# A change to a kernel

A Trainium2 kernel in raw Bass. Each change is traced through the code before it is run; then its result is given, and at the end why.

## The inputs

From the reference program:

~~~python
kernel_name = 'mk_decoder_postln_d1_seqx_r8_5469e0'
~~~

The reference program's inputs, by name, type and shape:

~~~text
x: float32 [16, 64, 512]
ctx_4096: float32 [16, 64, 512]
L0_attn_Wq: float32 [512, 512]
L0_attn_Wk: float32 [512, 128]
L0_attn_Wv: float32 [512, 128]
L0_attn_Wo: float32 [512, 512]
L0_xattn_Wq: float32 [512, 64]
L0_xattn_Wkv: float32 [1024, 64]
L0_xattn_Wout: float32 [64, 512]
L0_xattn_b_out: float32 [64]
L0_xattn_g: float32 [1, 64, 1]
L0_ffn_gate_w: float32 [16, 512]
L0_ffn_bias: float32 [16]
L0_ffn_Wg: float32 [16, 256, 512]
L0_ffn_Wu: float32 [16, 256, 512]
L0_ffn_Wd: float32 [16, 512, 256]
L0_ffn_Sg: float32 [256, 512]
L0_ffn_Su: float32 [256, 512]
L0_ffn_Sd: float32 [512, 256]
~~~

## The kernel

This version passes the check below. Parts that the changes do not touch are left out, as marked.

~~~python
from contextlib import ExitStack
import concourse.bass as bass
import concourse.mybir as mybir
import numpy as np
F32, F16, BF16, U32 = mybir.dt.float32, mybir.dt.float16, mybir.dt.bfloat16, mybir.dt.uint32
ALU = mybir.AluOpType
ACT = mybir.ActivationFunctionType
AX = mybir.AxisListType
B, S, H = 16, 64, 512
PAIRS = B // 2
HC = H // 128
NHQ, NHKV, D = 32, 8, 16
REP = NHQ // NHKV
NKV = NHKV * D
XH, XD = 8, 64
E, TOPK, I = 16, 4, 256
EPS = 1e-5
WS = 64.0
NEG = -1e30
# ... lines 20 to 24 left out
def due(count):
    return not isinstance(count, int) or count > 0
def decoder_layer(nc, d):
    ctx = ExitStack()
    with ctx:
        def sb(name, shape, dt=F32):
            return ctx.enter_context(nc.sbuf_tensor(name, shape, dt))
        pairs_stack = ExitStack()
        def sb_pairs(name, shape, dt=F32):
            return pairs_stack.enter_context(nc.sbuf_tensor(name, shape, dt))
        def sem(name):
            return ctx.enter_context(nc.semaphore(name))
        ident = sb("ident", [128, 128])
        eps = sb("eps", [128, 1])
        gbias = sb("gbias", [128, E])
# ... lines 40 to 44 left out
        before = sb("before", [128, E, E])
        rope = sb_pairs("rope", [128, 2, 16])
        kmask = sb_pairs("kmask", [128, NHKV])
        mask_q = sb_pairs("mask_q", [128, 128], BF16)
        mask_k = sb_pairs("mask_k", [128, NHKV, S], BF16)
        onesbd = sb_pairs("onesbd", [128, 128])
        wqkv_h = sb_pairs("wqkv_h", [128, HC, 768], F16)
        wqkv_l = sb_pairs("wqkv_l", [128, HC, 768], F16)
        wo = sb_pairs("wo", [128, REP, H])
        xwq_h = sb_pairs("xwq_h", [128, H], F16)
        xwq_l = sb_pairs("xwq_l", [128, H], F16)
        xwk_h = sb_pairs("xwk_h", [128, H], F16)
        xwk_l = sb_pairs("xwk_l", [128, H], F16)
        wv_in = sb_pairs("wv_in", [XD, XH, XD])
        wout_in = sb_pairs("wout_in", [XD, XH, XD])
        pbd = sb_pairs("pbd", [128, XH, 2, XD])
        pmean = sb_pairs("pmean", [128, XH])
        xvec = sb_pairs("xvec", [128, 2 + XD])
        bmean = sb_pairs("bmean", [128, 1])
        bc = sb_pairs("bc", [128, 1])
        pause = sb_pairs("pause", [128, 1])
        gw_in = sb_pairs("gw_in", [128, HC, E])
        gw_h = sb_pairs("gw_h", [128, HC, E], F16)
        gw_l = sb_pairs("gw_l", [128, HC, E], F16)
# ... lines 69 to 105 left out
        mask_q_in = prob[:].rearrange("p b g m -> p (b g m)")[:, 0:128]
        mask_k_in = prob[:, 1, 0:NHKV, :]
        zero = sb_pairs("zero", [128, H])
        w_in = k_t[:].rearrange("p b t c -> p (b t c)")[:, 0:HC * 768].rearrange("p (c n) -> p c n", c=HC)
        xw_in = x_q[:].rearrange("p b t c -> p (b t c)")[:, 0:2 * H].rearrange("p (c n) -> p c n", c=2)
# ... lines 111 to 123 left out
        pf = ctx.enter_context(nc.psum_tensor("pf", [128, 512], F32))
        pk = ctx.enter_context(nc.psum_tensor("pk", [128, 1024], F32))
        px = ctx.enter_context(nc.psum_tensor("px", [128, 1024], F32))
# ... lines 127 to 133 stand in the diff
        s_qkt, s_qts, s_kbd, s_sc = (sem(n) for n in ("s_qkt", "s_qts", "s_kbd", "s_sc"))
        s_amax, s_asub, s_aexp, s_asum, s_arec = (sem(n) for n in ("s_amax", "s_asub", "s_aexp", "s_asum", "s_arec"))
        s_anorm, s_pt, s_pts, s_pv, s_ot, s_wo = (sem(n) for n in ("s_anorm", "s_pt", "s_pts", "s_pv", "s_ot", "s_wo"))
        s_ln1, s_rs1 = sem("s_ln1"), sem("s_rs1")
        s_ch, s_cl, s_x1h, s_x1l = (sem(n) for n in ("s_ch", "s_cl", "s_x1h", "s_x1l"))
        s_kmm, s_kmax, s_kneg, s_kexp, s_ktr, s_kts = (sem(n) for n in ("s_kmm", "s_kmax", "s_kneg", "s_kexp", "s_ktr", "s_kts"))
        s_kx, s_kxs, s_m, s_krec, s_mts = (sem(n) for n in ("s_kx", "s_kxs", "s_m", "s_krec", "s_mts"))
        s_qmm, s_qmax, s_qsub, s_qexp, s_qsum, s_qrec = (sem(n) for n in ("s_qmm", "s_qmax", "s_qsub", "s_qexp", "s_qsum", "s_qrec"))
        s_qnorm, s_qtr, s_xq = (sem(n) for n in ("s_qnorm", "s_qtr", "s_xq"))
        s_fin, s_oc, s_osq, s_var, s_vln, s_rst = (sem(n) for n in ("s_fin", "s_oc", "s_osq", "s_var", "s_vln", "s_rst"))
        s_ln2, s_rs2, s_x2st, s_x2t, s_xfh, s_xfl, s_gate, s_score = (
            sem(n) for n in ("s_ln2", "s_rs2", "s_x2st", "s_x2t", "s_xfh", "s_xfl", "s_gate", "s_score"))
        s_y2 = sem("s_y2")
        s_zero, s_ldsh, s_x2w = sem("s_zero"), sem("s_ldsh"), sem("s_x2w")
        s_out = [sem(f"s_out{i}") for i in range(4)]
# ... lines 149 to 176 stand in the diff
                def load_xt(j):
                    if due(j):
                        sp.wait_ge(s_xl, j)
                    sp.dma_start(xt_st[:], d["xt"][bass.ds(j, 1)].rearrange("o p c t -> (o p) c t")).then_inc(s_ld_xt, 16)
                def load_x(j):
                    if due(4 * j - 3):
                        sp.wait_ge(s_ln1, 4 * j - 3)
                    sp.dma_start(x_st[:], d["x"][bass.ds(j, 1)].rearrange("o p h -> (o p) h")).then_inc(s_ld_x, 16)
                def load_c(j):
                    if due(2 * j):
                        sp.wait_ge(s_cl, 2 * j)
                    sp.dma_start(ctx_st[:], d["ctx"][bass.ds(j, 1)].rearrange("o p h -> (o p) h")).then_inc(s_ld_c, 16)
                def load_ct(j):
# ... lines 190 to 227 stand in the diff
                store_x2(PAIRS - 1)
                sp.wait_ge(s_zero, 16)
            @block.tensor
            def _(pe):
                def qkv(j):
                    pe.wait_ge(s_xh, j + 1)
                    pe.wait_ge(s_xl, j + 1)
# ... lines 235 to 238 left out
                    parts = [(xt_h, wqkv_h), (xt_h, wqkv_l), (xt_l, wqkv_h)]
                    for lo, n in ((0, 512), (512, 256)):
                        for i, (x, w) in enumerate(parts):
                            for c in range(HC):
# ... lines 243 to 245 left out
                def turn_qk(j):
# ... lines 247 to 253 left out
                def scores(j, b):
# ... lines 255 to 265 left out
                PT_BANK = [1024, 0, 512, 1024]
                def turn_prob(j, t):
# ... lines 268 to 273 left out
                    for g in range(2):
                        gp = 2 * half + g
                        for rp in range(2):
                            lo = PT_BANK[t] + 256 * g + 128 * rp
                            mm = pe.transpose(pa[:, lo:lo + 128],
# ... lines 279 to 281 left out
                def weigh_values(j):
# ... lines 283 to 289 left out
                def out_proj(j):
                    pe.wait_ge(s_ot, j + 1)
                    for r in range(REP):
# ... lines 293 to 307 stand in the diff
                        pe.wait_ge(s_cl, 2 * j + b + 1)
                    if due(8 * j + u):
                        pe.wait_ge(s_kexp, 8 * j + u)
                    pe.matmul(pk[:, 0:512], xwk_h[:, 128 * dt:128 * dt + 128], cs[:, b, :], start=True, stop=False)
                    pe.matmul(pk[:, 0:512], xwk_l[:, 128 * dt:128 * dt + 128], cs[:, b, :], start=False,
                              stop=True).then_inc(s_kmm, 1)
                def k_turn(j, u):
                    pe.wait_ge(s_kexp, 8 * j + u + 1)
                    if due(8 * j + u):
                        pe.wait_ge(s_kts, 8 * j + u)
                    for t in range(4):
                        mm = pe.transpose(pk[:, 512 + 128 * t:640 + 128 * t], k_e[:, u % 2, 128 * t:128 * t + 128], ident[:])
                    mm.then_inc(s_ktr, 1)
                def k_contract(j):
# ... lines 322 to 328 stand in the diff
                                           start=(t == 0), stop=(t == 3))
# ... lines 330 to 335 stand in the diff
                                       pbd[:, h].rearrange("p b o -> p (b o)"), start=True, stop=True)
                    mm.then_inc(s_m, 1)
                def q_product(j, u):
                    b, nt = u // 4, u % 4
                    if nt == 0:
                        pe.wait_ge(s_x1l, 2 * j + b + 1)
                    if due(8 * j + u):
                        pe.wait_ge(s_qsub, 8 * j + u)
                    pe.matmul(px[:, 0:512], xs[:, b, 128 * nt:128 * nt + 128], xwq_h[:], start=True, stop=False)
                    pe.matmul(px[:, 0:512], xs[:, b, 128 * nt:128 * nt + 128], xwq_l[:], start=False,
                              stop=True).then_inc(s_qmm, 1)
                def q_turn(j, u):
                    pe.wait_ge(s_qnorm, 8 * j + u + 1)
                    if due(8 * j + u):
                        pe.wait_ge(s_xq, 8 * j + u)
# ... lines 351 to 358 stand in the diff
                            mm = pe.matmul(pf[64 * b:64 * b + 64, :], m_t[:, t, b, :], x_q[:, b, t, :],
                                           start=(t == 0), stop=(t == 3))
                    mm.then_inc(s_fin, 1)
                def variance(j):
                    pe.wait_ge(s_osq, j + 1)
                    pe.matmul(pf[:], onesbd[:], osq[:], start=True, stop=True).then_inc(s_var, 1)
                def turn_x2(j):
                    pe.wait_ge(s_ln2, 4 * j + 4)
                    pe.wait_ge(s_vln, j + 1)
                    for c in range(HC):
                        mm = pe.transpose(pf[:, 128 * c:128 * c + 128], x2_st[:, 128 * c:128 * c + 128], ident[:])
                    mm.then_inc(s_x2t, 1)
                def gate(j):
                    pe.wait_ge(s_xfl, j + 1)
                    pe.wait_ge(s_xfh, j + 1)
                    parts = [(xf_h, gw_h), (xf_h, gw_l), (xf_l, gw_h), (xf_l, gw_l)]
                    for i, (x, w) in enumerate(parts):
                        for c in range(HC):
# ... lines 377 to 404 stand in the diff
                                turn_qk(j + 1)
                            if u == 3:
                                scores(j + 1, 0)
                            if u == 4:
                                scores(j + 1, 1)
                            if u == 5:
                                turn_prob(j + 1, 0)
                                turn_prob(j + 1, 1)
                            if u == 6:
                                turn_prob(j + 1, 2)
                                turn_prob(j + 1, 3)
                            if u == 7:
                                weigh_values(j + 1)
                        if prev:
                            if u == 6:
# ... lines 420 to 426 stand in the diff
                    for b in range(2):
                        mm = pe.matmul(pf[64 * b:64 * b + 64, 64 * h:64 * h + 64], wv_in[:, h, :], wout_in[:, h, :],
# ... lines 429 to 437 stand in the diff
                    act.wait_ge(s_ld_xt, 16 * (j + 1))
                    if due(j):
                        act.wait_ge(s_qkv, j)
                    act.activation(xt_h[:], xt_st[:], ACT.Copy).then_inc(s_xh, 1)
                def values(j):
# ... lines 443 to 445 left out
                    for b in range(2):
                        for g in range(2):
                            act.activation(vbd[64 * g:64 * g + 64, b, :, g, :],
                                           pa[64 * b:64 * b + 64, 640:768].rearrange("p (a g d) -> p a g d", a=4, g=2)[:, :, g, :],
                                           ACT.Copy, scale=1 / WS).then_inc(s_vbd, 1)
                def q_out(j):
                    act.wait_ge(s_qkt, j + 1)
                    if due(2 * j):
                        act.wait_ge(s_sc, 2 * j)
                    act.activation(q_t[:].rearrange("p b r q -> p r b q"),
                                   pa[:, 1024:1536].rearrange("p (r b q) -> p r b q", r=REP, b=2), ACT.Copy).then_inc(s_qts, 1)
                def a_exp(j, b):
                    act.wait_ge(s_asub, 2 * j + b + 1)
                    act.activation(prob[:, b], prob[:, b], ACT.Exp, scale=D ** -0.5).then_inc(s_aexp, 1)
                PT_BANK = [1024, 0, 512, 1024]
                def prob_out(j, t):
# ... lines 462 to 468 left out
                def o_out(j):
                    act.wait_ge(s_pv, j + 1)
                    if due(j):
                        act.wait_ge(s_wo, j)
                    act.activation(o_t[:].rearrange("p r b q -> p b r q"),
                                   pa[:, 0:512].rearrange("p (b r q) -> p b r q", r=REP, b=2), ACT.Copy).then_inc(s_ot, 1)
                def root1(j):
                    act.wait_ge(s_ln1, 4 * j + 3)
                    act.activation(ln1[:], mv1[:, 1:2], ACT.Ln, bias=eps[:]).then_inc(s_rs1, 1)
                    act.wait_ge(s_rs1, 2 * j + 1)
                    act.activation(rstd1[:], ln1[:], ACT.Exp, scale=-0.5).then_inc(s_rs1, 1)
                def split_c(j, b):
                    act.wait_ge(s_ld_c, 16 * (j + 1))
                    if due(8 * j - 4 + 4 * b):
                        act.wait_ge(s_kmm, 8 * j - 4 + 4 * b)
                    act.activation(cs[64 * b:64 * b + 64, b, :], ctx_st[64 * b:64 * b + 64, :], ACT.Copy).then_inc(s_ch, 1)
                def split_x1(j, b):
                    act.wait_ge(s_ln1, 4 * j + 4)
                    if due(8 * j - 4 + 4 * b):
                        act.wait_ge(s_qmm, 8 * j - 4 + 4 * b)
                    act.activation(xs[64 * b:64 * b + 64, b, :],
                                   xres[64 * b:64 * b + 64, bass.ds(j, 1), :].rearrange("p o h -> p (o h)"),
                                   ACT.Copy).then_inc(s_x1h, 1)
                def k_exp(j, u):
# ... lines 493 to 509 left out
                def kx_out(j):
                    act.wait_ge(s_kx, j + 1)
                    if due(j):
                        act.wait_ge(s_m, j)
                    act.activation(kx[:], pf[:], ACT.Copy).then_inc(s_kxs, 1)
# ... lines 515 to 532 left out
                def root_o(j):
                    act.wait_ge(s_var, j + 1)
                    act.activation(ort[:], pf[:], ACT.Ln, bias=eps[:]).then_inc(s_vln, 1)
                    act.wait_ge(s_vln, j + 1)
                    act.activation(ort[:], ort[:], ACT.Exp, scale=-0.5).then_inc(s_rst, 1)
                def root2(j):
# ... lines 539 to 541 left out
                    act.activation(rstd2[:], ln2[:], ACT.Exp, scale=-0.5).then_inc(s_rs2, 1)
                def x2t_hi(j):
                    act.wait_ge(s_x2t, j + 1)
                    act.activation(xf_h[:, bass.ds(j, 1)].rearrange("p o c t -> p (o c t)"), pf[:], ACT.Copy).then_inc(s_xfh, 1)
                def score_out(j):
# ... lines 547 to 593 stand in the diff
                            if u == 5:
                                root2(j - 1)
                            if u == 6:
# ... lines 597 to 603 stand in the diff
                                q_out(j + 1)
                            if u in (3, 4):
                                a_exp(j + 1, u - 3)
# ... lines 607 to 625 stand in the diff
                    dve.wait_ge(s_qkv, j + 1)
                    if due(j):
# ... lines 628 to 630 left out
                    dve.tensor_tensor(qk_cos[:].rearrange("p a b c -> p a (b c)"), qk.rearrange("p a b c -> p a (b c)"),
                                      rope[:, 0, :].unsqueeze(1).to_broadcast([128, n, 16]), ALU.mult).then_inc(s_rope, 1)
                    for half in range(2):
                        dve.tensor_tensor(qk_sin[:, :, half, :], qk[:, :, 1 - half, :],
                                          rope[:, 1, 8 * half:8 * half + 8].unsqueeze(1).to_broadcast([128, n, 8]),
                                          ALU.mult).then_inc(s_rope, 1)
                    dve.wait_ge(s_rope, 4 * j + 3)
                    dve.tensor_tensor(qk_cos[:], qk_cos[:], qk_sin[:], ALU.add).then_inc(s_rope, 1)
                def key_blocks(j):
                    dve.wait_ge(s_qkt, j + 1)
                    if due(2 * j):
                        dve.wait_ge(s_sc, 2 * j)
                    dve.tensor_tensor(kbd[:],
                                      pa[:, 768:896].rearrange("p (b m) -> p b m", b=2).unsqueeze(2).to_broadcast([128, 2, NHKV, S]),
                                      kmask[:].unsqueeze(1).unsqueeze(3).to_broadcast([128, 2, NHKV, S]), ALU.mult).then_inc(s_kbd, 1)
                def a_softmax(j, b):
# ... lines 647 to 654 left out
                def a_total(j, b):
# ... lines 656 to 661 left out
                def norm1_stats(j):
# ... lines 663 to 670 left out
                def norm1(j):
                    dve.wait_ge(s_rs1, 2 * j + 2)
                    dve.tensor_scalar(xres[:, bass.ds(j, 1), :].rearrange("p o h -> p (o h)"), y1[:], mv1[:, 0:1], rstd1[:],
                                      ALU.subtract, ALU.mult).then_inc(s_ln1, 1)
                def k_max(j, u):
                    dve.wait_ge(s_kmm, 8 * j + u + 1)
                    if due(8 * j - 7 + u):
                        dve.wait_ge(s_kexp, 8 * j - 7 + u)
                    dve.tensor_reduce(kmx[:, u:u + 1], pk[:, 0:512], AX.X, ALU.min).then_inc(s_kmax, 1)
# ... lines 680 to 696 left out
                def k_sums(j):
                    dve.wait_ge(s_kexp, 8 * j + 8)
                    if due(j):
                        dve.wait_ge(s_mts, j)
                    dve.reciprocal(krec[:], ksum[:]).then_inc(s_krec, 1)
                def m_out(j):
# ... lines 703 to 710 left out
                def norm2_stats(j):
                    dve.wait_ge(s_rst, j + 1)
                    dve.scalar_tensor_tensor(y2[:], oc[:], xvec[:, 1:2], ort[:], ALU.mult, ALU.mult).then_inc(s_ln2, 1)
                    dve.wait_ge(s_ln2, 4 * j + 1)
                    dve.tensor_tensor(y2[:], y2[:], xres[:, bass.ds(j, 1), :].rearrange("p o h -> p (o h)"),
                                      ALU.add).then_inc(s_y2, 1)
# ... lines 717 to 721 left out
                def norm2(j):
# ... lines 723 to 725 left out
                    dve.tensor_scalar(x2_st[:], y2[:], mv2[:, 0:1], rstd2[:], ALU.subtract, ALU.mult).then_inc(s_ln2, 1)
                def x2t_lo(j):
# ... lines 728 to 766 stand in the diff
                                key_blocks(j + 1)
                            if u == 3:
                                a_softmax(j + 1, 0)
                            if u == 4:
                                a_total(j + 1, 0)
                                a_softmax(j + 1, 1)
                            if u == 5:
                                a_total(j + 1, 1)
                        if prev and u == 5:
                            norm2_stats(j - 1)
                dve.memset(vbd[:], 0.0).then_inc(s_setv, 1)
# ... lines 778 to 804 stand in the diff
                    pool.wait_ge(s_arec, 2 * j + b + 1)
                    pool.tensor_tensor(prob[:, b], prob[:, b], arec[:, b, :].unsqueeze(2).to_broadcast([128, 16, S]),
                                       ALU.mult).then_inc(s_anorm, 1)
                def q_norm(j, u):
                    pool.wait_ge(s_qrec, 8 * j + u + 1)
                    q = q_e[:, u % 2, :].rearrange("p (h d) -> p h d", d=XD)
                    pool.tensor_tensor(q, q, qrec[:, u, :].unsqueeze(2).to_broadcast([128, XH, XD]),
                                       ALU.mult).then_inc(s_qnorm, 1)
# ... lines 813 to 816 left out
                def split_x(j):
                    pool.wait_ge(s_ld_xt, 16 * (j + 1))
                    pool.wait_ge(s_xh, j + 1)
                    if due(j):
                        pool.wait_ge(s_qkv, j)
                    pool.tensor_tensor(xt_l[:], xt_st[:], xt_h[:], ALU.subtract).then_inc(s_xl, 1)
                def split_c(j, b):
                    pool.wait_ge(s_ch, 2 * j + b + 1)
                    if due(8 * j - 4 + 4 * b):
                        pool.wait_ge(s_kmm, 8 * j - 4 + 4 * b)
                    pool.tensor_tensor(cs[64 - 64 * b:128 - 64 * b, b, :], ctx_st[64 * b:64 * b + 64, :],
                                       cs[64 * b:64 * b + 64, b, :], ALU.subtract).then_inc(s_cl, 1)
                def split_x1(j, b):
                    pool.wait_ge(s_x1h, 2 * j + b + 1)
                    if due(8 * j - 4 + 4 * b):
                        pool.wait_ge(s_qmm, 8 * j - 4 + 4 * b)
# ... lines 833 to 884 stand in the diff
        sg = sb("sg", [128, 2, I])
        z = sb("z", [128, 2, I])
# ... lines 887 to 895 left out
        SLOT, GUC = WEXP // 6, 4 * I * HC // 2
# ... lines 897 to 949 left out
        PIECES = [(0, 512), (512, GUC)]
# ... lines 951 to 953 left out
        with nc.Block() as block:
# ... lines 955 to 970 left out
            def _(pe):
# ... lines 972 to 1026 left out
                def project(q):
                    own = (q - 2) % 4 // 2
# ... lines 1029 to 1087 left out
            def _(act):
# ... lines 1089 to 1111 left out
                def split_gu(s, piece):
                    lo, hi = PIECES[piece]
# ... lines 1114 to 1116 left out
                def split_x(q):
                    act.activation(xg_h[:, q % 2].rearrange("p c t -> p (c t)"), pa[:, XT[q % 2]], ACT.Copy).then_inc(s_gxh, 1)
# ... lines 1119 to 1174 left out
                with act.Fori(1, n - 1) as p:
# ... lines 1176 to 1183 left out
                act.wait_ge(s_sty[0], 32 * n - 16)
                out(1)
                act.wait_ge(s_y, 4 * n)
# ... lines 1187 to 1192 stand in the diff
                    act.wait_ge(s_rs3, 2 * i + 1)
                    act.activation(rstd3[:, i, :], ln3[:, i, :], ACT.Exp, scale=-0.5).then_inc(s_rs3, 1)
            @block.vector
            def _(dve):
# ... lines 1197 to 1301 left out
                def split_gu(s, piece):
                    lo, hi = PIECES[piece]
                    dve.scalar_tensor_tensor(w_l[:, s, lo:hi], gu_raw[:, s, lo:hi], WS, w_h[:, s, lo:hi],
                                             ALU.mult, ALU.subtract).then_inc(s_gul, 1)
                def split_x(q):
                    dve.tensor_tensor(xg_l[:, q % 2].rearrange("p c t -> p (c t)"), pa[:, XT[q % 2]],
                                      xg_h[:, q % 2].rearrange("p c t -> p (c t)"), ALU.subtract).then_inc(s_gxl, 1)
# ... lines 1309 to 1373 left out
            def _(pool):
                def load_x(t, q, count):
                    pool.tensor_copy(at_x[:, q:q + 1], ids[:, bass.ds(t, 1)]).then_inc(s_stage, 1)
                    pool.wait_ge(s_stage, count + 1)
                    pool.sem_inc(s_passed, 1)
                    pool.indirect_dma_start(xg[:, q], None, x2_rows, bass.IndirectOffsetOnAxis(ap=at_x[:, q:q + 1], axis=0)).then_inc(s_ldx[q], 16)
# ... lines 1380 to 1440 left out
def layouts(i):
# ... lines 1442 to 1445 left out
    wo = i["L0_attn_Wo"].reshape(NHKV, REP, D, H).transpose(1, 0, 2, 3).reshape(REP, 128, H)
    wqkv = np.concatenate([wq, i["L0_attn_Wk"], i["L0_attn_Wv"]], 1)
# ... lines 1448 to 1455 left out
    mask_k = np.where(q[None, :] > q[:, None], np.float32(NEG), np.float32(0))[:, None, :].repeat(NHKV, 1)
    mask_q = np.tile(np.eye(S, dtype=np.float32), (1, 2))
    mask_q, mask_k = (np.concatenate([m, np.zeros_like(m)], 0) for m in (mask_q, mask_k))
# ... lines 1459 to 1492 left out
~~~

## The check

Each version is built for the chip and then run in the instruction-level simulator with its race detector on. The run must end, and the outputs must be finite and agree with the reference within bounds. A version can fail by a data race, a semaphore race, a deadlock, NaN or inf, wrong values, a read of memory that it has not written, or a refusal by the build. The simulator fills memory that was never written with NaN and refuses most reads of bytes that still belong to an earlier tile.

## Change 1, to the kernel above

~~~diff
--- before.py
+++ after.py
@@ -127,7 +127,7 @@
         pgu = pk[:].rearrange("p (i c) -> p i c", i=2)
         py = px[:].rearrange("p (i c) -> p i c", i=2)
         pzt = pf[:, 0:256]
-        s_const, s_wraw = sem("s_const"), sem("s_wraw")
+        s_const, s_wraw, s_wqkv, s_wh, s_wl = (sem(n) for n in ("s_const", "s_wraw", "s_wqkv", "s_wh", "s_wl"))
         s_setv, s_setp, s_seta = sem("s_setv"), sem("s_setp"), sem("s_seta")
         s_ld_xt, s_ld_x, s_ld_c, s_ld_ct = (sem(n) for n in ("s_ld_xt", "s_ld_x", "s_ld_c", "s_ld_ct"))
         s_xh, s_xl, s_qkv, s_rope, s_vbd = (sem(n) for n in ("s_xh", "s_xl", "s_qkv", "s_rope", "s_vbd"))
@@ -149,28 +149,29 @@
         s_route, s_gu, s_sg, s_z, s_zt, s_zh, s_zl, s_y, s_acc = (
             sem(n) for n in ("s_route", "s_gu", "s_sg", "s_z", "s_zt", "s_zh", "s_zl", "s_y", "s_acc"))
         s_stat3, s_rs3, s_norm3 = sem("s_stat3"), sem("s_rs3"), sem("s_norm3")
-        SETA, SETV = 5, 16
-        def walk(eng, attention, iteration):
-            attention(0)
-            iteration(0, True, True, False)
-            iteration(1, True, True, True)
-            with eng.Fori(2, PAIRS - 1) as j:
-                iteration(j, True, True, True)
-            iteration(PAIRS - 1, False, True, True)
-            iteration(PAIRS, False, False, True)
+        SETA, SETV = 3, 15
+        def walk(eng, iteration):
+            iteration(-1, True, True, False, False)
+            iteration(0, True, True, True, False)
+            iteration(1, True, True, True, True)
+            with eng.Fori(2, PAIRS - 2) as j:
+                iteration(j, True, True, True, True)
+            iteration(PAIRS - 2, True, False, True, True)
+            iteration(PAIRS - 1, False, False, True, True)
+            iteration(PAIRS, False, False, False, True)
         def q_tile(j, u, lag):
             v = u - 2 - lag
             return (j, v) if v >= 0 else (j - 1, v + 8)
-        def q_runs(j, u, lag, keys, prev):
-            return keys if u - 2 - lag >= 0 else prev
+        def q_runs(u, lag, own, prev):
+            return own if u - 2 - lag >= 0 else prev
         def k_tile(j, u):
-            return (j, u - 1) if u >= 1 else (j - 1, 7)
-        def k_runs(u, keys, prev):
-            return keys if u >= 1 else prev
+            return (j + 1, u - 1) if u >= 1 else (j, 7)
+        def k_runs(u, ahead, own):
+            return ahead if u >= 1 else own
         CONSTS = [("ident", ident), ("rope", rope), ("kmask", kmask), ("mask_q", mask_q_in), ("mask_k", mask_k_in),
                   ("onesbd", onesbd)]
-        RAW = [("wqkv", w_in), ("wo", wo), ("xw", xw_in), ("wv", wv_in), ("wout", wout_in), ("xvec", xvec),
-               ("gw", gw_in), ("gbias", gbias), ("before", before)]
+        RAW = [("xw", xw_in), ("wv", wv_in), ("wout", wout_in), ("xvec", xvec),
+               ("gw", gw_in), ("wo", wo), ("gbias", gbias), ("before", before)]
         with nc.Block() as block:
             @block.sync
             def _(sp):
@@ -190,38 +191,35 @@
                     if due(j):
                         sp.wait_ge(s_kx, j)
                     sp.dma_start(ctxt_st[:], d["ctxt"][bass.ds(j, 1)].rearrange("o p c t -> (o p) c t")).then_inc(s_ld_ct, 16)
-                def iteration(j, last):
-                    if last < 2:
+                def iteration(j, ahead, more):
+                    if more:
                         load_xt(j + 2)
-                    load_ct(j)
-                    if last < 3:
+                    if ahead:
+                        load_ct(j + 1)
                         load_x(j + 1)
-                        load_c(j + 1)
+                    if more:
+                        load_c(j + 2)
                 def store_x2(j):
                     sp.wait_ge(s_x2st, j + 1)
                     if due(16 * j):
                         sp.wait_ge(s_x2w, 16 * j)
                     sp.dma_start(x2_rows[bass.ds(128 * j, 128)], xres[:, bass.ds(j, 1), :].rearrange("p o h -> p (o h)")).then_inc(s_x2w, 16)
-                for name, tile in RAW[:1]:
-                    sp.dma_start(tile[:], d[name]).then_inc(s_wraw, 16)
+                sp.dma_start(w_in[:], d["wqkv"]).then_inc(s_wqkv, 16)
                 load_xt(0)
+                load_c(0)
                 for name, tile in CONSTS:
                     sp.dma_start(tile[:], d[name]).then_inc(s_const, 16)
-                for name, tile in RAW[1:]:
+                for name, tile in RAW:
                     sp.dma_start(tile[:], d[name]).then_inc(s_wraw, 16)
-                load_c(0)
-                load_x(0)
-                load_xt(1)
-                iteration(0, 1)
-                iteration(1, 1)
+                for j in range(-1, 2):
+                    iteration(j, True, True)
                 with sp.Fori(2, PAIRS - 2) as j:
-                    iteration(j, 1)
+                    iteration(j, True, True)
                     store_x2(j - 2)
                 sp.dma_start(y_rows[128 * TILES // 2:].rearrange("(t p) h -> p t h", p=128),
                              zero[:].unsqueeze(1).to_broadcast([128, TILES // 2, H])).then_inc(s_zero, 16)
-                iteration(PAIRS - 2, 2)
+                iteration(PAIRS - 2, True, False)
                 store_x2(PAIRS - 4)
-                iteration(PAIRS - 1, 3)
                 store_x2(PAIRS - 3)
                 sp.dma_start(sh_raw, d["wsh"]).then_inc(s_ldsh, 16)
                 store_x2(PAIRS - 2)
@@ -293,15 +291,13 @@
                         mm = pe.matmul(pa[:, 512:1024], o_t[:, r].rearrange("p b q -> p (b q)"), wo[:, r, :],
                                        start=(r == 0), stop=(r == REP - 1))
                     mm.then_inc(s_wo, 1)
-                def attention(j):
-                    qkv(j)
-                    turn_qk(j)
-                    scores(j, 0)
-                    scores(j, 1)
-                    for t in range(4):
-                        turn_prob(j, t)
-                    weigh_values(j)
-                    out_proj(j)
+                def setup():
+                    pe.wait_ge(s_wraw, 16 * len(RAW))
+                    for h in range(XH):
+                        for b in range(2):
+                            mm = pe.matmul(pf[64 * b:64 * b + 64, 64 * h:64 * h + 64], wv_in[:, h, :], wout_in[:, h, :],
+                                           start=True, stop=True)
+                    mm.then_inc(s_setp, 1)
                 def k_product(j, u):
                     b, dt = u // 4, u % 4
                     if dt == 0:
@@ -322,7 +318,7 @@
                     pe.wait_ge(s_kts, 8 * j + 8)
                     pe.wait_ge(s_ld_ct, 16 * (j + 1))
                     if due(j):
-                        pe.wait_ge(s_score, j)
+                        pe.wait_ge(s_mts, j)
                     for t in range(4):
                         for b in range(2):
                             mm = pe.matmul(pf[64 * b:64 * b + 64, :], ctxt_st[:, t, 64 * b:64 * b + 64], k_t[:, b, t, :],
@@ -330,6 +326,8 @@
                     mm.then_inc(s_kx, 1)
                 def k_matrix(j):
                     pe.wait_ge(s_kxs, j + 1)
+                    if due(j):
+                        pe.wait_ge(s_score, j)
                     for h in range(XH):
                         p = 64 * (h % 2)
                         mm = pe.matmul(pf[p:p + 64, 128 * (h // 2):128 * (h // 2) + 128], kx[:, 64 * h:64 * h + 64],
@@ -351,8 +349,10 @@
                     for t in range(4):
                         mm = pe.transpose(px[:, 512 + 128 * t:640 + 128 * t], q_e[:, u % 2, 128 * t:128 * t + 128], ident[:])
                     mm.then_inc(s_qtr, 1)
-                def final(j):
+                def final(j, next_too):
                     pe.wait_ge(s_mts, j + 1)
+                    if next_too:
+                        pe.wait_ge(s_kxs, j + 2)
                     pe.wait_ge(s_xq, 8 * j + 8)
                     for t in range(4):
                         for b in range(2):
@@ -377,28 +377,27 @@
                             mm = pe.matmul(pf[:, 0:E], x[:, bass.ds(j, 1), c, :].rearrange("p o t -> p (o t)"), w[:, c, :],
                                            start=(i == 0 and c == 0), stop=(i == 3 and c == HC - 1))
                     mm.then_inc(s_gate, 1)
-                def iteration(j, attend, keys, prev):
+                def iteration(j, ahead, more, own, prev):
                     for u in range(8):
                         qj, qu = q_tile(j, u, 0)
                         tj, tu = q_tile(j, u, 2)
+                        if q_runs(u, 2, own, prev):
+                            q_turn(tj, tu)
+                        if ahead:
+                            k_product(j + 1, u)
+                        if k_runs(u, ahead, own):
+                            k_turn(*k_tile(j, u))
+                        if q_runs(u, 0, own, prev):
+                            q_product(qj, qu)
                         if prev and u == 5:
                             variance(j - 1)
-                        if keys:
-                            k_product(j, u)
-                        if q_runs(j, u, 0, keys, prev):
-                            q_product(qj, qu)
-                        if q_runs(j, u, 2, keys, prev):
-                            q_turn(tj, tu)
-                        if k_runs(u, keys, prev):
-                            k_turn(*k_tile(j, u))
-                        if prev:
-                            if u == 0:
-                                k_contract(j - 1)
-                            if u == 2:
-                                k_matrix(j - 1)
-                            if u == 4:
-                                final(j - 1)
-                        if attend:
+                        if prev and u == 0:
+                            k_matrix(j - 1)
+                        if own and u == 0:
+                            k_contract(j)
+                        if prev and u == 4:
+                            final(j - 1, own)
+                        if ahead:
                             if u == 1:
                                 qkv(j + 1)
                             if u == 2:
@@ -420,7 +419,7 @@
                                 turn_x2(j - 1)
                             if u == 7:
                                 gate(j - 1)
-                        if attend and u == 7:
+                        if ahead and u == 7:
                             out_proj(j + 1)
                 pe.wait_ge(s_wraw, 16 * len(RAW))
                 for h in range(XH):
@@ -429,9 +428,10 @@
                                        start=True, stop=True)
                 mm.then_inc(s_setp, 1)
                 pe.wait_ge(s_const, 16 * len(CONSTS))
+                pe.wait_ge(s_wl, 2)
+                pe.wait_ge(s_seta, SETA)
                 pe.wait_ge(s_setv, SETV)
-                pe.wait_ge(s_seta, SETA)
-                walk(pe, attention, iteration)
+                walk(pe, iteration)
             @block.scalar
             def _(act):
                 def split_x(j):
@@ -547,47 +547,32 @@
                     act.wait_ge(s_gate, j + 1)
                     act.activation(score[:, bass.ds(j, 1), :].rearrange("p o e -> p (o e)"), pf[:, 0:E], ACT.Copy,
                                    scale=-1 / WS).then_inc(s_score, 1)
-                def attention(j):
-                    split_x(j)
-                    values(j)
-                    q_out(j)
-                    a_exp(j, 0)
-                    a_exp(j, 1)
-                    for t in range(4):
-                        prob_out(j, t)
-                    o_out(j)
-                    split_c(j, 0)
-                    split_c(j, 1)
-                    root1(j)
-                    split_x1(j, 0)
-                    split_x1(j, 1)
-                def iteration(j, attend, keys, prev):
+                def iteration(j, ahead, more, own, prev):
                     for u in range(8):
                         qj, qu = q_tile(j, u, 0)
                         tj, tu = q_tile(j, u, 2)
-                        if attend and u == 0:
+                        if ahead and u == 0:
                             split_x(j + 1)
-                        if attend and u == 7:
+                        if ahead and u == 7:
                             o_out(j + 1)
-                        if q_runs(j, u, 2, keys, prev):
+                        if q_runs(u, 2, own, prev):
                             q_tout(tj, tu)
-                        if k_runs(u, keys, prev):
+                        if k_runs(u, ahead, own):
                             k_out(*k_tile(j, u))
-                        if prev:
-                            if u == 1:
-                                kx_out(j - 1)
-                            if u == 5:
-                                root_o(j - 1)
-                        if keys:
-                            k_exp(j, u)
-                        if q_runs(j, u, 0, keys, prev):
+                        if own and u == 1:
+                            kx_out(j)
+                        if prev and u == 5:
+                            root_o(j - 1)
+                        if ahead:
+                            k_exp(j + 1, u)
+                        if q_runs(u, 0, own, prev):
                             q_exp(qj, qu)
-                        if keys and prev:
-                            if u == 0:
-                                split_c(j, 1)
-                                root1(j)
-                            if u in (1, 2):
-                                split_x1(j, u - 1)
+                        if ahead and u == 0:
+                            split_c(j + 1, 1)
+                        if own and u == 0:
+                            root1(j)
+                        if own and u in (1, 2):
+                            split_x1(j, u - 1)
                         if prev:
                             if u == 4:
                                 centre(j - 1)
@@ -597,7 +582,7 @@
                                 x2t_hi(j - 1)
                             if u == 7:
                                 score_out(j - 1)
-                        if attend:
+                        if ahead:
                             if u == 1:
                                 values(j + 1)
                             if u == 2:
@@ -607,19 +592,22 @@
                             if u == 5:
                                 prob_out(j + 1, 0)
                                 prob_out(j + 1, 1)
-                            if u == 6:
-                                split_c(j + 1, 0)
-                                prob_out(j + 1, 2)
-                                prob_out(j + 1, 3)
+                        if more and u == 6:
+                            split_c(j + 2, 0)
+                        if ahead and u == 6:
+                            prob_out(j + 1, 2)
+                            prob_out(j + 1, 3)
                 act.preload_act_table_set("natural_log_exp_and_others")
+                act.wait_ge(s_wqkv, 16)
+                for c in range(0, HC, 2):
+                    act.activation(wqkv_h[:, c:c + 2, :], w_in[:, c:c + 2, :], ACT.Copy, scale=WS).then_inc(s_wh, 1)
+                split_c(0, 0)
                 act.wait_ge(s_wraw, 16 * len(RAW))
-                for lo in range(0, HC, 2):
-                    act.activation(wqkv_h[:, lo:lo + 2, :], w_in[:, lo:lo + 2, :], ACT.Copy, scale=WS).then_inc(s_seta, 1)
+                act.activation(xwk_h[:], xw_in[:, 1, :], ACT.Copy, scale=-1.0).then_inc(s_seta, 1)
                 act.activation(xwq_h[:], xw_in[:, 0, :], ACT.Copy, scale=WS).then_inc(s_seta, 1)
-                act.activation(xwk_h[:], xw_in[:, 1, :], ACT.Copy, scale=-1.0).then_inc(s_seta, 1)
                 act.activation(gw_h[:], gw_in[:], ACT.Copy, scale=WS).then_inc(s_seta, 1)
                 act.wait_ge(s_setv, SETV)
-                walk(act, attention, iteration)
+                walk(act, iteration)
             @block.vector
             def _(dve):
                 def rotate(j):
@@ -728,39 +716,29 @@
                     dve.wait_ge(s_xfh, j + 1)
                     dve.tensor_tensor(xf_l[:, bass.ds(j, 1)].rearrange("p o c t -> p (o c t)"), pf[:],
                                       xf_h[:, bass.ds(j, 1)].rearrange("p o c t -> p (o c t)"), ALU.subtract).then_inc(s_xfl, 1)
-                def attention(j):
-                    rotate(j)
-                    key_blocks(j)
-                    for b in range(2):
-                        a_softmax(j, b)
-                    for b in range(2):
-                        a_total(j, b)
-                    norm1_stats(j)
-                    norm1(j)
-                def iteration(j, attend, keys, prev):
+                def iteration(j, ahead, more, own, prev):
                     for u in range(8):
                         qj, qu = q_tile(j, u, 0)
                         tj, tu = q_tile(j, u, 1)
                         if u == 0 and prev:
-                            k_sums(j - 1)
-                        if u == 0 and prev and keys:
+                            m_out(j - 1)
+                        if u == 0 and own:
+                            k_sums(j)
                             norm1_stats(j)
-                        if u == 1 and prev and keys:
+                        if u == 1 and own:
                             norm1(j)
                         if prev:
                             if u == 6:
                                 norm2(j - 1)
                             if u == 7:
                                 x2t_lo(j - 1)
-                        if q_runs(j, u, 1, keys, prev):
+                        if q_runs(u, 1, own, prev):
                             q_total(tj, tu)
-                        if keys:
-                            k_max(j, u)
-                        if q_runs(j, u, 0, keys, prev):
+                        if ahead:
+                            k_max(j + 1, u)
+                        if q_runs(u, 0, own, prev):
                             q_max(qj, qu)
-                        if prev and u == 2:
-                            m_out(j - 1)
-                        if attend:
+                        if ahead:
                             if u == 1:
                                 rotate(j + 1)
                             if u == 2:
@@ -778,27 +756,30 @@
                 dve.memset(zero[:], 0.0).then_inc(s_setv, 1)
                 dve.memset(pbd[:], 0.0).then_inc(s_setv, 1)
                 dve.memset(eps[:], EPS).then_inc(s_setv, 1)
+                for c in range(0, HC, 2):
+                    dve.wait_ge(s_wh, c // 2 + 1)
+                    dve.scalar_tensor_tensor(wqkv_l[:, c:c + 2, :], w_in[:, c:c + 2, :], WS, wqkv_h[:, c:c + 2, :],
+                                             ALU.mult, ALU.subtract).then_inc(s_wl, 1)
+                dve.wait_ge(s_const, 16 * len(CONSTS))
+                dve.tensor_copy(mask_q[:], mask_q_in).then_inc(s_setv, 1)
+                dve.tensor_copy(mask_k[:], mask_k_in).then_inc(s_setv, 1)
                 dve.wait_ge(s_wraw, 16 * len(RAW))
-                dve.wait_ge(s_const, 16 * len(CONSTS))
+                dve.tensor_reduce(bmean[:], xvec[:, 2:2 + XD], AX.X, ALU.add).then_inc(s_setv, 1)
                 dve.wait_ge(s_seta, SETA)
-                for raw, hi, lo in ((w_in[:], wqkv_h[:], wqkv_l[:]), (xw_in[:, 0, :], xwq_h[:], xwq_l[:]),
-                                    (gw_in[:], gw_h[:], gw_l[:])):
+                for raw, hi, lo in ((xw_in[:, 0, :], xwq_h[:], xwq_l[:]), (gw_in[:], gw_h[:], gw_l[:])):
                     dve.scalar_tensor_tensor(lo, raw, WS, hi, ALU.mult, ALU.subtract).then_inc(s_setv, 1)
                 dve.scalar_tensor_tensor(xwk_l[:], xw_in[:, 1, :], -1.0, xwk_h[:], ALU.mult, ALU.subtract).then_inc(s_setv, 1)
-                dve.tensor_reduce(bmean[:], xvec[:, 2:2 + XD], AX.X, ALU.add).then_inc(s_setv, 1)
                 dve.wait_ge(s_setp, 1)
                 dve.tensor_reduce(pmean[:], pf[:].rearrange("p (h o) -> p h o", o=XD), AX.X, ALU.add).then_inc(s_setv, 1)
-                dve.wait_ge(s_setv, 10)
                 dve.scalar_tensor_tensor(bc[:], bmean[:], -1 / XD, xvec[:, 0:1], ALU.mult, ALU.add).then_inc(s_setv, 1)
+                dve.wait_ge(s_setv, 11)
                 dve.tensor_scalar(pmean[:], pmean[:], 1 / XD, None, ALU.mult).then_inc(s_setv, 1)
-                dve.wait_ge(s_setv, 12)
+                dve.wait_ge(s_setv, 13)
                 for b in range(2):
                     rows = slice(64 * b, 64 * b + 64)
                     dve.tensor_tensor(pbd[rows, :, b, :], pf[rows, :].rearrange("p (h o) -> p h o", o=XD),
                                       pmean[rows, :].unsqueeze(2).to_broadcast([64, XH, XD]), ALU.subtract).then_inc(s_setv, 1)
-                dve.tensor_copy(mask_q[:], mask_q_in).then_inc(s_setv, 1)
-                dve.tensor_copy(mask_k[:], mask_k_in).then_inc(s_setv, 1)
-                walk(dve, attention, iteration)
+                walk(dve, iteration)
             @block.gpsimd
             def _(pool):
                 def a_norm(j, b):
@@ -833,52 +814,41 @@
                     pool.tensor_tensor(xs[64 - 64 * b:128 - 64 * b, b, :],
                                        xres[64 * b:64 * b + 64, bass.ds(j, 1), :].rearrange("p o h -> p (o h)"),
                                        xs[64 * b:64 * b + 64, b, :], ALU.subtract).then_inc(s_x1l, 1)
-                def attention(j):
-                    split_x(j)
-                    a_norm(j, 0)
-                    a_norm(j, 1)
-                    pool.wait_ge(s_anorm, 2 * j + 2)
-                    split_c(j, 0)
-                    pool.wait_ge(s_cl, 2 * j + 1)
-                    split_c(j, 1)
-                    pool.wait_ge(s_cl, 2 * j + 2)
-                    split_x1(j, 0)
-                    pool.wait_ge(s_x1l, 2 * j + 1)
-                    split_x1(j, 1)
-                    pool.wait_ge(s_x1l, 2 * j + 2)
-                def iteration(j, attend, keys, prev):
+                def iteration(j, ahead, more, own, prev):
                     for u in range(8):
                         tj, tu = q_tile(j, u, 1)
-                        if attend and u == 0:
+                        if ahead and u == 0:
                             split_x(j + 1)
-                        if keys and prev:
-                            if u == 1:
-                                pool.wait_ge(s_cl, 2 * j + 2)
-                            if u in (2, 3):
-                                if due(2 * j + u - 1):
-                                    pool.wait_ge(s_x1l, 2 * j + u - 1)
-                        if attend and u == 7:
-                            pool.wait_ge(s_cl, 2 * j + 3)
-                        if q_runs(j, u, 1, keys, prev):
+                        if ahead and u == 1:
+                            pool.wait_ge(s_cl, 2 * j + 4)
+                        if own and u in (2, 3):
+                            if due(2 * j + u - 1):
+                                pool.wait_ge(s_x1l, 2 * j + u - 1)
+                        if more and u == 7:
+                            pool.wait_ge(s_cl, 2 * j + 5)
+                        if q_runs(u, 1, own, prev):
                             q_norm(tj, tu)
-                        if keys and prev:
-                            if u < 3:
+                        if u < 3 and prev:
+                            if due(8 * j + u - 2):
+                                pool.wait_ge(s_qnorm, 8 * j + u - 2)
+                        if ahead and u == 0:
+                            pool.wait_ge(s_xl, j + 2)
+                            split_c(j + 1, 1)
+                        if own and u in (1, 2):
+                            split_x1(j, u - 1)
+                        if ahead and u in (4, 5):
+                            a_norm(j + 1, u - 4)
+                        if more and u == 6:
+                            pool.wait_ge(s_anorm, 2 * j + 4)
+                            if own:
                                 if due(8 * j + u - 2):
                                     pool.wait_ge(s_qnorm, 8 * j + u - 2)
-                            if u == 0:
-                                split_c(j, 1)
-                            if u in (1, 2):
-                                split_x1(j, u - 1)
-                        if attend:
-                            if u in (4, 5):
-                                a_norm(j + 1, u - 4)
-                            if u == 6:
-                                if due(8 * j + u - 2):
-                                    pool.wait_ge(s_qnorm, 8 * j + u - 2)
-                                split_c(j + 1, 0)
+                            split_c(j + 2, 0)
                         if prev and u == 7:
                             keep_x2(j - 1)
-                walk(pool, attention, iteration)
+                split_c(0, 0)
+                pool.wait_ge(s_cl, 1)
+                walk(pool, iteration)
         pairs_stack.close()
         w_h = sb("w_h", [128, 2, WEXP], F16)
         w_l = sb("w_l", [128, 2, WEXP], F16)
@@ -1187,6 +1157,7 @@
                 act.wait_ge(s_sty[1], 32 * n - 16)
                 out(2)
                 shared(LATE)
+                act.preload_act_table_set("natural_log_exp_and_others")
                 for i in range(PAIRS):
                     act.wait_ge(s_stat3, 2 * i + 2)
                     act.activation(ln3[:, i, :], mv3[:, i, 1:2], ACT.Ln, bias=eps[:]).then_inc(s_rs3, 1)
~~~

### Trace

1. Hunks in order.
 - Semaphores s_wqkv, s_wh and s_wl are added.
 - SETA goes from 5 to 3, SETV from 16 to 15. walk starts at iteration(-1) with flags ahead, more, own, prev. RAW loses wqkv and is reordered.
 - SP: new load order; load_ct and load_x run for j+1, load_c for j+2.
 - PE: setup() is defined. k_contract waits on s_mts, k_matrix on s_score, final also on s_kxs. The iteration is reordered, and PE waits s_wl 2.
 - ACT: key work runs one pair ahead; wqkv_h is split under s_wh; split_c(0,0) comes early.
 - DVE: m_out moves to u=0, k_sums to own, k_max to j+1. The setup chain is reordered and its waits become 11 and 13.
 - Pool: self-waits are renumbered, with a first split_c(0,0).
 - Tail: one more ACT table preload.

2. Do the setup counts close? s_seta: xwk_h, xwq_h and gw_h give 3. s_setv: vbd, zero, pbd, eps reach 4; masks 6; bmean 7; xwq_l and gw_l 9; xwk_l 10; pmean reduction 11; bc 12; pmean scale 13; two pbd writes 15. That equals SETV. s_wh and s_wl each reach 2. setup() is never called; the inline copy still increments s_setp once.

3. Are the aliased staging buffers safe? w_in lies in k_t. ACT's k_out follows a PE turn, and PE has passed `pe.wait_ge(s_wl, 2)`. xw_in lies in x_q, and its readers are under s_setv, which ACT waits for in full. The masks lie in prob and DVE reads them before count 15; the walk of PE starts only after that. cs is written early by split_c(0,0); its declaration is left out, and none of the printed aliases overlays it.

4. SP trips. Iteration(-1): load_xt(1) waits s_xl 1, load_ct(0) and load_x(0) have no wait due, load_c(1) waits s_cl 2, met by split_c(0,1) at u=0 of iteration(-1). Iteration 3: load_xt(5) waits s_xl 5, load_ct(4) waits s_kx 4, load_x(4) waits s_ln1 13, load_c(5) waits s_cl 10; all are met inside iteration 3. Iteration 6 has more=False, so it loads ctxt 7 and x 7 only. xt 7 and ctx 7 came in iteration 5. No DMA is missing, and the stores still cover 0 to 7.

5. Does pf (one bank) stay ordered? In iteration j, u=0, k_matrix(j-1) waits s_kxs j and s_score j-1. m_out(j-1) then raises s_mts to j, taking one increment per pair as final's `s_mts, j + 1` implies. k_contract(j) waits for exactly that. kx_out(j) raises s_kxs to j+1, and `pe.wait_ge(s_kxs, j + 2)` in final(j-1) waits for j+1. variance, turn_x2 and gate follow, and score_out(j-1) opens the next k_matrix. For j=0, k_contract has no due wait, but SETV covers the setup read. At j=8 own is False and final drops the wait. The bank is never shared.

6. Can m_out at the head of u=0 deadlock? It needs k_matrix(j-1). PE before it has q_turn(j-1,4) on s_qnorm 8j-3, k_product(j+1,0) on s_kexp 8j+8, k_turn(j,7), and q_product(j-1,6). Their producers all sit in iteration j-1 at u=7 or earlier. m_out's own lines are left out, but final(j-2) ran at u=4 of iteration j-1. No cycle appears.

7. Pool counts. split_c(j+1,1) brings s_cl to 2j+4 and split_c(j+2,0) to 2j+5, matching the waits at u=1 and u=7. At j=-1, s_anorm 2 is met by a_norm(0,1) at u=5. At u=6, q_norm(j,3) gives 8j+4, the value waited for. At j=8, u<3 waits 62, 63, 64, all produced by then. ACT's split_c(j+2,0) waits s_kmm 8j+12, which k_product(j+1,3) gives at u=3.

8. The DVE setup chain, in order: `dve.tensor_reduce(bmean[:], ...)` (count 7), a wait on s_seta, three splits, a wait on s_setp, the pmean reduction (count 11), then `dve.scalar_tensor_tensor(bc[:], bmean[:], -1 / XD, ...)` and only afterwards `dve.wait_ge(s_setv, 11)`. Which wait orders bc's read behind the bmean write? Before the change, `dve.wait_ge(s_setv, 10)` stood above bc and covered bmean's count 9. Now no s_setv wait precedes bc.

9. Could another wait close it indirectly? s_seta comes from ACT, which up to there waits s_wqkv, s_ld_c and s_wraw. s_setp comes from PE, which waits only s_wraw. Neither engine waits on s_setv before raising those. s_wh and s_const come earlier than bmean. So no semaphore path runs from bmean to bc; only queue order remains. The Trainium skill's VectorE page says the pipeline drain does not make a same-engine read-after-write safe, and that AWS's compiler treats it as needing a semaphore. The same page measures that one intervening DVE op removes the stale read; here four intervene, so the bytes on silicon would probably be right. That is an observation about timing, not a semaphore edge.

10. How does the remaining code treat such pairs? k_sums waits s_mts j before rewriting krec, though m_out is on the same queue. norm2_stats waits s_ln2 before reading its own y2. The pmean scale waits 11 behind the reduction at 11, and pbd waits 13 behind the scale. bc is the one printed DVE read of its own queue's result with no wait.

11. Tail preload: a table set is loaded before Ln and Exp, which the ScalarE page places together in that set. It changes no memory.

12. Weighing: pipeline shift, loads, pf order and counts all close. The open place is the bmean to bc read in setup. A detector that demands a semaphore edge reports it before any walk begins; one that accepts DVE queue order, or the four intervening ops, lets the version through. The forecast is a data race on bmean, with a pass as the alternative.

Verdict before the run: it fails with a data race (chance of passing: 36 in 100).

### Result

The version failed with a data race.

~~~text
RaceCondition: Single-core race (core 0)
READ(bmean) without proper synchronization with prior op WRITE(bmean) which is DVE instruction #9, but this READ is only synchronized with DVE instructions through #0.
Prior Instruction I-2575 : DVE TensorReduce wait:S[s_wraw]>=128 out=[dt.float32@bmean_set:[[1, 128], [1, 1]]] in=[dt.float32@xvec_set+2:[[66, 128], [1, 64]]] op=AluOpType.add axis=AxisListType.X  update:S[s_setv]++1
Current Instruction I-2582 : DVE TensorScalarPtr out=[dt.float32@bc_set:[[1, 128], [1, 1]]] in=[dt.float32@bmean_set:[[1, 128], [1, 1]], -0.015625, dt.float32@xvec_set:[[66, 128], [1, 1]]] op0=AluOpType.mult reverse0=False op1=AluOpType.add reverse1=False apply_transpose=False is_tensor_scalar_addr=False is_scalar_tensor_tensor=True is_tensor_tensor_scan=False negate_second_output=False  update:S[s_setv]++1
~~~

## Trying a fix

Step 8 found it. The READ in I-2582 is bc's; the WRITE in I-2575, DVE instruction #9, is bmean's reduction, while the READ is synchronized only through #0. `dve.wait_ge(s_setv, 11)` stands one line too low; above bc it covers bmean's count 7 and pmean's 11.

~~~diff
--- before.py
+++ after.py
@@ -772,6 +772,6 @@
                 dve.wait_ge(s_setp, 1)
                 dve.tensor_reduce(pmean[:], pf[:].rearrange("p (h o) -> p h o", o=XD), AX.X, ALU.add).then_inc(s_setv, 1)
+                dve.wait_ge(s_setv, 11)
                 dve.scalar_tensor_tensor(bc[:], bmean[:], -1 / XD, xvec[:, 0:1], ALU.mult, ALU.add).then_inc(s_setv, 1)
-                dve.wait_ge(s_setv, 11)
                 dve.tensor_scalar(pmean[:], pmean[:], 1 / XD, None, ALU.mult).then_inc(s_setv, 1)
                 dve.wait_ge(s_setv, 13)
~~~

Eleven increments precede the moved wait, so it can be met and orders both bc's read of bmean and the scale's read of pmean. bc still raises 12 and the scale 13, so the later wait and SETV stay right. The move adds no deadlock. What remains is a second fault in the shifted pipeline, hidden because the run stopped in setup; the printed counts close, but left-out waits cannot be checked. Chance of passing: 80 in 100.

The patched version passed the check.

The run confirms that moving `dve.wait_ge(s_setv, 11)` above `bc` removes the race and that no second fault shows in the simulator; the patched version was not run on a chip. The patch cures the fault. Count 7 would have been enough for `bmean`; the wait for 11 also orders `bc` behind the `pmean` reduction, and the scale below needs that wait anyway. The change keeps its pipeline, and no other place needs mending.

## Why change 1 failed

The deciding rule behind the message: for the race detector, a DVE read of a DVE result needs a wait that covers the write, or an explicit drain. The VectorE page agrees that the pipeline drain does not make such a read safe. Before the change, `dve.wait_ge(s_setv, 10)` stood above `bc` and covered the `bmean` write, then count 9.

On a chip the VectorE page measured that one intervening DVE op removes the stale read. Four stand here: the three splits and the `pmean` reduction. Harm is therefore unlikely, though that page gives a measurement rather than a guarantee; not run.

The trace in hindsight. The forecast was right, and steps 8 and 9 decided it: no `s_setv` wait before `bc`, and no path through `s_seta` or `s_setp`. The four intervening ops are counted correctly.

Step 6 left the unseen lines of `m_out` open and concluded only that no cycle appears. Step 5 took one increment of `s_mts` per pair from the wait in `final`. Step 3 rested on a left-out declaration of `cs`.

The result settles the doubt of step 12: the checker does not accept DVE queue order or intervening ops. The patched version passed, so in the simulator no fault shows in the counts, loads and `pf` order of steps 2 to 7.

To carry over. When a setup chain on one engine is reordered and its waits renumbered, check for each same-engine read whether a wait that covers its producer, directly or through another engine's semaphore, still stands above it; intervening DVE instructions do not satisfy the race detector.
